# A change to a kernel

A Trainium2 kernel in raw Bass. Each change is traced through the code before it is run; then its result is given, and at the end why.

## The inputs

The reference program's inputs, by name, type and shape:

~~~text
x: float32 [64, 128, 128]
ctx_1024: float32 [64, 77, 128]
fside_BxSxS2_0: float32 [64, 128, 77]
mask_BxSxS2_ff0: float32 [64, 128, 77]
L0_attn_w_qkv: float32 [384, 128]
L0_attn_w_swiglu: float32 [256, 128]
L0_attn_w_out: float32 [128, 128]
L0_xattn_Wq: float32 [128, 128]
L0_xattn_bq: float32 [128]
L0_xattn_Wk: float32 [128, 128]
L0_xattn_bk: float32 [128]
L0_xattn_Wv: float32 [128, 128]
L0_xattn_bv: float32 [128]
L0_xattn_Wo: float32 [128, 128]
L0_xattn_bo: float32 [128]
L0_ffn_router_w: float32 [8, 128]
L0_ffn_expert_bias: float32 [8]
L0_ffn_w1: float32 [8, 256, 128]
L0_ffn_w3: float32 [8, 256, 128]
L0_ffn_w2: float32 [8, 128, 256]
L0_ffn_sw1: float32 [2, 256, 128]
L0_ffn_sw3: float32 [2, 256, 128]
L0_ffn_sw2: float32 [2, 128, 256]
L1_attn_W_in: float32 [128, 512]
L1_attn_b_in: float32 [512]
L1_attn_conv_w: float32 [256, 1, 4]
L1_attn_conv_b: float32 [256]
L1_attn_x_proj_w: float32 [256, 48]
L1_attn_dt_proj_w: float32 [16, 256]
L1_attn_dt_bias: float32 [256]
L1_attn_A_log: float32 [256, 16]
L1_attn_D_param: float32 [256]
L1_attn_W_out: float32 [256, 128]
L1_attn_b_out: float32 [128]
L1_xattn_Wq: float32 [128, 1024]
L1_xattn_bq: float32 [1024]
L1_xattn_Wk: float32 [128, 1024]
L1_xattn_bk: float32 [1024]
L1_xattn_Wv: float32 [128, 1024]
L1_xattn_bv: float32 [1024]
L1_xattn_Wo: float32 [1024, 128]
L1_xattn_bo: float32 [128]
L1_xattn_ln_gamma: float32 [128]
L1_xattn_ln_beta: float32 [128]
L1_ffn_w_gate: float32 [512, 128]
L1_ffn_w_up: float32 [512, 128]
L1_ffn_w_down: float32 [128, 512]
~~~

## The kernel

This version passes the check below. Parts that the changes do not touch are left out, as marked.

~~~python
from contextlib import ExitStack
import numpy as np
import concourse.bass as bass
from concourse import mybir
F32 = mybir.dt.float32
BF16 = mybir.dt.bfloat16
U32 = mybir.dt.uint32
ALU = mybir.AluOpType
ACT = mybir.ActivationFunctionType
AX = mybir.AxisListType
ds = bass.ds
B, T, D = 64, 128, 128
# ... lines 13 to 29 left out
        self.sem = sem
        self.per_pass = per_pass
    def at(self, done, k):
        return done * self.per_pass + k
def behind(i, n):
    return not isinstance(i, int) or i >= n
# ... lines 36 to 43 left out
        self.own, self.own_ctx = [], ExitStack()
# ... lines 45 to 49 left out
        self.own, self.own_ctx = [], ExitStack()
# ... lines 51 to 113 left out
def phase_aft(core):
    nc = core.nc
    x = core.x
    with ExitStack() as ctx:
# ... lines 118 to 142 left out
        v_ps = ps("a_v_ps", [128, GB, 128])
# ... lines 144 to 147 left out
        o_ps = v_ps
# ... lines 149 to 156 left out
        k_ready = sig("a_k_ready")
        q_ready = sig("a_q_ready")
        v_ready = sig("a_v_ready")
# ... lines 160 to 181 left out
        def on(g):
            return 0 <= g < NG
# ... lines 184 to 244 left out
        def _(act):
# ... lines 246 to 256 left out
            def copy_xnT(g):
                act.wait_ge(x_turned.sem, x_turned.at(g, 1))
                if g >= 2:
                    act.wait_ge(v_ready.sem, v_ready.at(g - 2, 1))
                nc.scalar.activation(xnT[:, g % 2, :], turn_ps[:, :], ACT.Copy).then_inc(xnT_ready.sem, 1)
            def square_k(g):
                act.wait_ge(k_ready.sem, k_ready.at(g, 1))
# ... lines 264 to 298 left out
            def copy_yT(g):
# ... lines 300 to 302 left out
                nc.scalar.activation(yT[:, :], turn_ps[:, :], ACT.Copy).then_inc(yT_ready.sem, 1)
# ... lines 304 to 328 left out
        def _(dve):
            def weigh(g):
                dve.wait_ge(w_ready.sem, w_ready.at(g, 1))
                dve.wait_ge(v_ready.sem, v_ready.at(g, 1))
                if g >= 1:
                    dve.wait_ge(kvsum_ready.sem, kvsum_ready.at(g - 1, 1))
                nc.vector.tensor_tensor(w_kv[:, 1, :, :], w_kv[:, 0, :, :], v_ps[:, :, :],
# ... lines 336 to 381 left out
        def _(pe):
# ... lines 383 to 397 left out
            def project_k(g):
# ... lines 399 to 401 left out
                project(g, k_ps, 1, k_ready)
# ... lines 403 to 406 left out
            def project_v(g):
# ... lines 408 to 411 left out
                project(g, v_ps, 2, v_ready)
# ... lines 413 to 471 left out
def phase_cross0(core):
    nc = core.nc
    x = core.x
    heads, dk, quads = 16, 8, 4
    per = heads // quads
    slots, v_slots = 5, 6
    with ExitStack() as ctx:
# ... lines 479 to 492 left out
        k_own = sb("b_k_own", [128, slots, per, S2])
        v_own = sb("b_v_own", [S2, v_slots, per * 128])
        p = sb("b_p", [128, slots, heads, S2])
        pT = sb("b_pT", [S2, per, quads, 128])
# ... lines 497 to 499 left out
        s_ps = ps("b_s_ps", [128, quads, 512])
        turn_ps = ps("b_turn_ps", [128, 2, 512])
        in_ps = ps("b_in_ps", [128, 512])
        c_ps = ps("b_c_ps", [128, 512])[:, 0:128]
        xT_ps, q_ps, k_ps = in_ps[:, 384:512], in_ps[:, 0:128], in_ps[:, 128:128 + S2]
        v_ps = in_ps[0:S2, 256:384]
        y_ps = s_ps[:, quads - 1, 384:512]
        scores = s_ps[:, :, 0:per * S2].rearrange("p r (j s) -> p r j s", s=S2)
        prepared = sig("b_prepared", 2)
# ... lines 509 to 516 left out
        k_ready = sig("b_k_ready")
        v_ready = sig("b_v_ready")
# ... lines 519 to 525 left out
        p_turned = sig("b_p_turned", per)
        pT_ready = sig("b_pT_ready", per)
        mixed = sig("b_mixed", per)
        cT_ready = sig("b_cT_ready")
        y_ready = sig("b_y_ready")
        x_steps = sig("b_x_steps", 2)
        def on(i, k):
            return not isinstance(i, int) or 0 <= i + k < B
        def around(eng, step):
            for i in range(-6, B + 1):
                step(i, i % slots)
        block = ctx.enter_context(nc.Block())
        @block.sync
        def _(sp):
            def load(i, s):
                if behind(i, 1):
                    sp.wait_ge(loaded.sem, loaded.at(i, 0))
                if behind(i, slots):
                    sp.wait_ge(projected.sem, projected.at(i - slots, 1))
                sp.dma_start(ctxT[:, s, :], core.ins["ctxT"][:, ds(i, 1), :].rearrange("p a s -> p (a s)")
                             ).then_inc(loaded.sem, 16)
                if behind(i, slots):
                    sp.wait_ge(side_ready.sem, side_ready.at(i - slots, 1))
                for n, name in enumerate(("fside", "mask")):
                    sp.dma_start(side[:, s, n, :], core.ins[name][ds(i, 1), :, :].rearrange("a t s -> (a t) s")
                                 ).then_inc(loaded.sem, 16)
            for i in range(B):
                load(i, i % slots)
            clear_spent(core, sp)
            sp.wait_ge(core.landed["m"].sem, core.landed["m"].value)
            sp.wait_ge(core.filled.sem, core.filled.value)
        @block.gpsimd
        def _(pool):
            def lower(i, s):
                pool.wait_ge(top_ready.sem, top_ready.at(i, 1))
                nc.gpsimd.tensor_tensor(p[:, s, :, :], p[:, s, :, :],
                                        top[:, s, :].unsqueeze(2).broadcast_to([128, heads, S2]),
                                        ALU.subtract).then_inc(lowered.sem, 1)
            def divide(i, s):
                pool.wait_ge(norm_steps.sem, norm_steps.at(i, 2))
                nc.gpsimd.tensor_tensor(p[:, s, :, :], p[:, s, :, :],
                                        norm[:, s, :].unsqueeze(2).broadcast_to([128, heads, S2]),
                                        ALU.mult).then_inc(p_normed.sem, 1)
            def add_side(i, s):
                pool.wait_ge(loaded.sem, loaded.at(i, 48))
                if behind(i, slots):
                    pool.wait_ge(biased.sem, biased.at(i - slots, 1))
                nc.gpsimd.tensor_tensor(side_sum[:, s, :], side[:, s, 0, :], side[:, s, 1, :],
                                        ALU.add).then_inc(side_ready.sem, 1)
            def add_bo(i, s):
                pool.wait_ge(x_normed.sem, x_normed.at(i, 1))
                nc.gpsimd.tensor_tensor(x[:, ds(i, 1), :].rearrange("p a d -> p (a d)"), xs[:, s, :],
                                        core.w["b_bo"][:, :], ALU.add).then_inc(bo_added.sem, 1)
            def step(i, s):
                if on(i, 3):
                    lower(i + 3, (s + 3) % slots)
                if on(i, 2):
                    divide(i + 2, (s + 2) % slots)
                if on(i, 5):
                    add_side(i + 5, s)
                    add_bo(i + 5, s)
            around(pool, step)
        @block.scalar
        def _(act):
            def normalise(i, s):
                if isinstance(i, int) and i == 0:
                    act.wait_ge(prepared.sem, prepared.at(0, 1))
                if behind(i, slots):
                    act.wait_ge(x_turned.sem, x_turned.at(i - slots, 1))
                    act.wait_ge(bo_added.sem, bo_added.at(i - slots, 1))
                nc.scalar.activation(xs[:, s, :], x[:, ds(i, 1), :].rearrange("p a d -> p (a d)"), ACT.Identity,
                                     bias=shift[:, ds(i, 1)],
                                     scale=core.rstd[:, ds(i, 1)]).then_inc(x_normed.sem, 1)
            def copy_xT(i, s):
                act.wait_ge(x_turned.sem, x_turned.at(i, 1))
                if behind(i, slots):
                    act.wait_ge(projected.sem, projected.at(i - slots, 1))
                nc.scalar.activation(xT[:, s, :], xT_ps, ACT.Copy).then_inc(xT_ready.sem, 1)
            def copy_q(i, s):
                act.wait_ge(projected.sem, projected.at(i, 1))
                if behind(i, slots):
# ... lines 607 to 612 stand in the diff
            def copy_p(i, s, j):
                act.wait_ge(p_turned.sem, p_turned.at(i, j + 1))
                if behind(i, 1):
                    act.wait_ge(mixed.sem, mixed.at(i - 1, j + 1))
                nc.scalar.activation(pT[:, j, :, :], turn_ps[0:S2, j % 2, :].rearrange("p (r t) -> p r t", t=128),
                                     ACT.Copy).then_inc(pT_ready.sem, 1)
            def copy_c(i, s):
                act.wait_ge(mixed.sem, mixed.at(i, per))
                if behind(i, slots):
                    act.wait_ge(y_ready.sem, y_ready.at(i - slots, 1))
# ... lines 623 to 628 stand in the diff
                    copy_xT(i + 5, s)
                for j in range(per):
                    if on(i, 0):
                        copy_p(i, s, j)
                    if j == 1 and on(i, 5):
                        copy_q(i + 5, s)
                if on(i, 3):
                    exp(i + 3, (s + 3) % slots)
                if on(i, 0):
                    copy_c(i, s)
            around(act, step)
            root_of_spread(core, act, "b")
        @block.vector
        def _(dve):
            nc.vector.scalar_tensor_tensor(shift[:, :], core.mean[:, :], -1.0, core.rstd[:, :],
                                           ALU.mult, ALU.mult).then_inc(prepared.sem, 1)
            nc.vector.memset(v_own[:, :, :], 0.0).then_inc(prepared.sem, 1)
            def keys(i, s):
                dve.wait_ge(q_ready.sem, q_ready.at(i, 1))
                if behind(i, slots):
                    dve.wait_ge(scored.sem, scored.at(i - slots, 1))
                nc.vector.scalar_tensor_tensor(
# ... lines 651 to 664 stand in the diff
                if behind(i, slots):
                    dve.wait_ge(p_turned.sem, p_turned.at(i - slots, per))
                nc.vector.tensor_tensor(
                    p[:, s, :, :].rearrange("p (r j) s -> p r j s", r=quads), scores,
                    side_sum[:, s, :].unsqueeze(1).unsqueeze(1).broadcast_to([128, quads, per, S2]),
                    ALU.add).then_inc(biased.sem, 1)
                dve.wait_ge(biased.sem, biased.at(i, 1))
                nc.vector.tensor_reduce(top[:, s, :], p[:, s, :, :], AX.X, ALU.max).then_inc(top_ready.sem, 1)
            def sums(i, s):
                dve.wait_ge(exped.sem, exped.at(i, 1))
                nc.vector.tensor_reduce(norm[:, s, :], p[:, s, :, :], AX.X, ALU.add).then_inc(norm_steps.sem, 1)
                dve.wait_ge(norm_steps.sem, norm_steps.at(i, 1))
                nc.vector.reciprocal(norm[:, s, :], norm[:, s, :]).then_inc(norm_steps.sem, 1)
            def leave(i, s):
                dve.wait_ge(y_ready.sem, y_ready.at(i, 1))
                dve.wait_ge(bo_added.sem, bo_added.at(i, 1))
                here = x[:, ds(i, 1), :].rearrange("p a d -> p (a d)")
                nc.vector.tensor_tensor(here, y_ps, here, ALU.add).then_inc(x_steps.sem, 1)
                dve.wait_ge(x_steps.sem, x_steps.at(i, 1))
                nc.vector.bn_stats(core.stats[:, ds(i, 1), :].rearrange("p a s -> p (a s)"),
                                   here).then_inc(x_steps.sem, 1)
            def step(i, s):
                if on(i, 3):
                    bias_max(i + 3, (s + 3) % slots)
                if on(i, -1):
                    leave(i - 1, (s - 1) % slots)
                if on(i, 2):
# ... lines 692 to 698 stand in the diff
        @block.tensor
        def _(pe):
            def turn_x(i, s):
# ... lines 702 to 707 stand in the diff
                pe.wait_ge(loaded.sem, loaded.at(i, 48))
                nc.tensor.matmul(q_ps, core.w["b_wq"][:, :], xT[:, s, :], start=True, stop=True)
                nc.tensor.matmul(k_ps, core.w["b_wk"][:, :], ctxT[:, s, :], start=True, stop=True)
                nc.tensor.matmul(v_ps, ctxT[:, s, :], core.w["b_wv"][:, :],
                                 start=True, stop=True).then_inc(projected.sem, 1)
            def score(i, s):
                pe.wait_ge(q_ready.sem, q_ready.at(i, 1))
                pe.wait_ge(k_ready.sem, k_ready.at(i, 1))
                if behind(i, 1):
                    pe.wait_ge(biased.sem, biased.at(i - 1, 1))
                if behind(i, 5):
                    pe.wait_ge(x_steps.sem, x_steps.at(i - 5, 1))
                for r in range(quads):
                    rows = slice(32 * r, 32 * r + 32)
                    last = nc.tensor.matmul(s_ps[:, r, 0:per * S2], qT[rows, s, :],
                                            k_own[rows, s, :, :].rearrange("p j s -> p (j s)"),
                                            start=True, stop=True)
                last.then_inc(scored.sem, 1)
            def turn_p(i, s, j):
                if j == 0:
                    pe.wait_ge(p_normed.sem, p_normed.at(i, 1))
                if j >= 2:
                    pe.wait_ge(pT_ready.sem, pT_ready.at(i, j - 1))
                elif behind(i, 1):
                    pe.wait_ge(pT_ready.sem, pT_ready.at(i - 1, j + 3))
                for r in range(quads):
                    last = nc.tensor.transpose(turn_ps[0:S2, j % 2, r * 128:(r + 1) * 128],
                                               p[:, s, per * r + j, :], core.ident[:, :])
                last.then_inc(p_turned.sem, 1)
            def mix(i, s, j):
                if j == 0:
                    pe.wait_ge(v_ready.sem, v_ready.at(i, 1))
                    if behind(i, 1):
                        pe.wait_ge(cT_ready.sem, cT_ready.at(i - 1, 1))
                pe.wait_ge(pT_ready.sem, pT_ready.at(i, j + 1))
                for r in range(quads):
                    cols = slice(32 * r, 32 * r + 32)
                    first = 32 * r + (128 - dk) * j
                    last = nc.tensor.matmul(c_ps[cols, :], v_own[:, i % v_slots, first:first + 32], pT[:, j, r, :],
                                            start=(j == 0), stop=(j == per - 1))
                last.then_inc(mixed.sem, 1)
            def project_out(i, s):
                pe.wait_ge(cT_ready.sem, cT_ready.at(i, 1))
                if on(i, 4):
                    pe.wait_ge(biased.sem, biased.at(i + 4, 1))
                else:
                    pe.wait_ge(x_steps.sem, x_steps.at(i - 1, 1))
                nc.tensor.matmul(y_ps, cT[:, s, :], core.w["b_wo"][:, :],
                                 start=True, stop=True).then_inc(y_ready.sem, 1)
            def step(i, s):
                if on(i, 5):
                    turn_x(i + 5, s)
                if on(i, 0):
                    turn_p(i, s, 0)
                    turn_p(i, s, 1)
                if on(i, 5):
                    project(i + 5, s)
                if on(i, -1):
                    project_out(i - 1, (s - 1) % slots)
                if on(i, 0):
                    mix(i, s, 0)
                    turn_p(i, s, 2)
                    mix(i, s, 1)
                    turn_p(i, s, 3)
                if on(i, 4):
                    score(i + 4, (s + 4) % slots)
                if on(i, 0):
                    mix(i, s, 2)
                    mix(i, s, 3)
            around(pe, step)
def phase_moe(core, block):
    nc = core.nc
    with ExitStack() as ctx:
        table = [ctx.enter_context(nc.sbuf_tensor(f"m_table{n}", [128, TILES], U32)) for n in range(2)]
        core.y_dram = nc.dram_tensor("m_y_scratch", [2 * B * T, D], F32, kind="Internal").ap()
        core.tabled = core.lasting("tabled", 1)
        core.rows_scattered = [core.lasting(f"m_scattered{n}", 128) for n in range(5)]
        core.y_scattered = [core.lasting(f"e_scattered{n}", 32) for n in range(8)]
        route_and_share(core, table, block)
        run_experts(core, table, core.y_dram, block)
def route_and_share(core, table, block):
# ... lines 789 to 791 left out
    slots = 5
    with ExitStack() as ctx:
# ... lines 794 to 859 left out
        core.shared_left = left
# ... lines 861 to 904 left out
        def _(act):
# ... lines 906 to 914 left out
            def double(g):
                act.wait_ge(x_normed.sem, x_normed.at(g, 1))
                nc.scalar.activation(xs[:, g % slots, 1, :, 0:D], xs[:, g % slots, 0, :, 0:D],
                                     ACT.Copy).then_inc(x_doubled.sem, 1)
            def copy_xT(g):
# ... lines 920 to 922 left out
                nc.scalar.activation(xT[:, g % 2, :], turn_ps[:, :], ACT.Copy).then_inc(xT_ready.sem, 1)
# ... lines 924 to 1148 left out
def run_experts(core, table, y_dram, block):
# ... lines 1150 to 1152 left out
    with ExitStack() as ctx:
# ... lines 1154 to 1182 left out
        prepared = sig("e_prepared", 3)
# ... lines 1184 to 1235 left out
        def _(act):
            def copy_xT(t):
# ... lines 1238 to 1240 left out
                nc.scalar.activation(xT[:, t % 2, :], turn_ps[:, t % 2, 0:ET], ACT.Copy).then_inc(xT_ready.sem, 1)
# ... lines 1242 to 1255 left out
        def _(dve):
# ... lines 1257 to 1288 left out
            last.then_inc(prepared.sem, 1)
            dve.wait_ge(prepared.sem, prepared.at(0, 1))
            nc.vector.tensor_tensor(core.conv_bias[:, :], core.tap_sum[:, :], core.w["s_b_in"][:, 0:halves], ALU.mult)
            nc.vector.tensor_tensor(core.early[:, :, :], core.early[:, :, :],
                                    core.w["s_b_in"][:, 0:halves].unsqueeze(2).broadcast_to(
                                        [128, halves, 3]), ALU.mult).then_inc(prepared.sem, 1)
            dve.wait_ge(prepared.sem, prepared.at(0, 2))
# ... lines 1296 to 1346 left out
def phase_scan(core, block):
# ... lines 1348 to 1364 left out
    with ExitStack() as ctx:
# ... lines 1366 to 1460 left out
        core.vp_dram = nc.dram_tensor("c_vp_scratch", [B * S2, 16 * 128], F32, kind="Internal").ap()
        lot_in = [sig(f"s_lot_in{n}", 16) for n in range(lot_slots)]
        core.lot_out = [sig(f"s_lot_out{n}", 16) for n in range(stages)]
# ... lines 1464 to 1679 left out
        def _(act):
# ... lines 1681 to 1696 left out
            def copy_xT(g, s):
# ... lines 1698 to 1702 left out
                nc.scalar.activation(xT[:, :, taps - 1:], f0_ps.rearrange("p (b t) -> p b t", t=T),
                                     ACT.Copy).then_inc(xT_ready.sem, 1)
# ... lines 1705 to 1728 left out
            def copy_proj(g, s):
# ... lines 1730 to 1733 left out
                nc.scalar.activation(bc_rows[:, :], f0_ps[rows_bc, :], ACT.Copy).then_inc(proj_copied.sem, 1)
                nc.scalar.activation(dtT[0:rank, :], f0_ps[rows_dt, :], ACT.Copy).then_inc(proj_copied.sem, 1)
# ... lines 1736 to 1800 left out
            def take_lot(unit):
# ... lines 1802 to 1806 left out
                nc.scalar.activation(stage[0:lot_width(j), unit % stages, :], f_ps[0:lot_width(j), bank_of(unit), :],
                                     ACT.Copy).then_inc(lot_taken.sem, 1)
# ... lines 1809 to 1815 left out
            def take_keys(k):
                act.wait_ge(keys_ready.sem, keys_ready.at(0, k + 1))
                act.wait_ge(bias_ready.sem, bias_ready.at(0, 1))
                for m in range(2):
                    last = nc.scalar.activation(quad_of(wqk, k, m), state[:, m, :], ACT.Copy)
                last.then_inc(keys_taken.sem, 1)
            def take_values(k):
                act.wait_ge(values_ready.sem, values_ready.at(0, k + 1))
                act.wait_ge(offset_ready.sem, offset_ready.at(0, 1))
                for m in range(2):
                    last = nc.scalar.activation(quad_of(wvo, k, m), y_ps[:, m, :], ACT.Copy)
                last.then_inc(values_taken.sem, 1)
            def take_bias():
                act.wait_ge(bias_ready.sem, bias_ready.at(0, 1))
                for m in range(2):
                    last = nc.scalar.activation(core.key_bias[:, fold_blocks * m:fold_blocks * (m + 1)],
                                                decay[:, m, 1, 0:fold_blocks], ACT.Copy)
# ... lines 1833 to 1838 left out
            nc.scalar.activation(core.w["c_bo"][:, :], f1_ps[:, 0:128], ACT.Copy).then_inc(offset_taken.sem, 1)
# ... lines 1840 to 2193 left out
def phase_cross1(core):
    nc = core.nc
    x = core.x
    heads, dk, banks = 16, 64, 4
    per = heads // banks
# ... lines 2199 to 2203 left out
    with ExitStack() as ctx:
# ... lines 2205 to 2237 left out
        scores = s_ps[:, :, 0:per * S2].rearrange("p r (j s) -> p r j s", s=S2)
# ... lines 2239 to 2266 left out
        def on(i):
            return 0 <= i < B
# ... lines 2269 to 2380 left out
        def _(act):
            def take_x(i):
# ... lines 2383 to 2385 left out
                nc.scalar.activation(xT[:, i % xT_slots, :], f_ps[:, x_no[i] % 2, 0:128],
                                     ACT.Copy, bias=1.0).then_inc(front_taken.sem, 1)
# ... lines 2388 to 2401 left out
            def exp(i):
                act.wait_ge(lowered.sem, lowered.at(i, 1))
                nc.scalar.activation(p[:, i % p_slots, :, :], p[:, i % p_slots, :, :], ACT.Exp,
                                     scale=dk ** -0.5).then_inc(exped.sem, 1)
            def copy_p(i, r):
# ... lines 2407 to 2409 left out
                if r < 2:
                    nc.scalar.activation(pT[:, i % 2, 4 * r:4 * r + 4, :],
                                         turn_ps[:, r, :].rearrange("p (c t) -> p c t", t=128),
                                         ACT.Copy).then_inc(pT_ready.sem, 1)
                else:
                    nc.scalar.activation(pT[:, i % 2, lumps - 2, :], turn_ps[:, 0, 0:128], ACT.Copy)
                    nc.scalar.activation(pT[0:last_lump, i % 2, lumps - 1, :], turn_ps[0:last_lump, 0, 128:256],
                                         ACT.Copy).then_inc(pT_ready.sem, 1)
# ... lines 2418 to 2432 left out
        def _(dve):
# ... lines 2434 to 2453 left out
            def lower(i):
# ... lines 2455 to 2457 left out
                nc.vector.tensor_tensor(
                    p[:, i % p_slots, :, :].rearrange("p (r j) s -> p r j s", r=banks), scores,
                    top[:, :].rearrange("p (r j) -> p r j", r=banks).unsqueeze(3).broadcast_to(
                        [128, banks, per, S2]), ALU.subtract).then_inc(lowered.sem, 1)
# ... lines 2462 to 2544 left out
        def _(pe):
# ... lines 2546 to 2566 left out
            def score(i):
# ... lines 2568 to 2573 left out
                for r in range(banks):
                    last = nc.tensor.matmul(scores[:, r, :, :], xT[:, i % xT_slots, :],
                                            k[:, g % 2, per * r:per * (r + 1), S2 * e:S2 * (e + 1)],
# ... lines 2577 to 2619 left out
def phase_quantised(core):
# ... lines 2621 to 2626 left out
    with ExitStack() as ctx:
# ... lines 2628 to 2684 left out
        def on(k, d, count=pairs):
            return 0 <= k + d < count
# ... lines 2687 to 2731 left out
        def _(act):
# ... lines 2733 to 2748 left out
            def copy_x(g):
# ... lines 2750 to 2752 left out
                nc.scalar.activation(xqT[:, g % 2, :, :].rearrange("p b t -> p (b t)"), xT_ps,
                                     ACT.Copy).then_inc(xT_ready.sem, 1)
# ... lines 2755 to 2766 left out
            def copy_h(k, e):
# ... lines 2768 to 2770 left out
                nc.scalar.activation(hqT[:, e, :], hT_ps[e], ACT.Copy).then_inc(hT_ready.sem, 1)
# ... lines 2772 to 2932 left out
        core = Core(nc, ctx, ins, out)
        core.x = core.sb("x", [128, B, 128])
        core.stats = core.sb("stats", [128, B, 6])
        core.mean = core.sb("mean", [128, B])
        core.rstd = core.sb("rstd", [128, B])
        core.stat_gap = core.sb("stat_gap", [128, B])
        core.stat_root = core.sb("stat_root", [128, B])
        core.stat_turn = core.sb("stat_turn", [128, B])
        core.minus_half = core.sb("minus_half", [128, B])
        core.euler = core.sb("euler", [128, 32])
        core.ln_eps = core.sb("ln_eps", [128, 1])
        core.neg_rate = core.sb("neg_rate", [128, 2, 16])
        core.rms_eps = core.sb("rms_eps", [128, 2 * GB])
        core.key_bias = core.sb("key_bias", [128, 16])
        core.decay_rate = core.sb("s_decay_rate", [128, 2, 16])
        core.tap_sum = core.sb("s_tap_sum", [128, 2])
        core.conv_bias = core.sb("s_conv_bias", [128, 2])
        core.early = core.sb("s_early", [128, 2, 3])
        core.skip_w = core.sb("s_skip_w", [128, 2, 128])
        core.folded = ctx.enter_context(nc.semaphore("folded"))
        core.rooted = ctx.enter_context(nc.semaphore("rooted"))
        core.rows_dram = nc.dram_tensor("m_rows_scratch", [FILLS * 128 * FILL_ROWS, ROW], F32, kind="Internal").ap()
        core.filled = Landed(ctx.enter_context(nc.semaphore("filled")), FILLS)
        core.x_early = [Landed(ctx.enter_context(nc.semaphore(f"x_early{g}")), 1) for g in range(EARLY)]
        core.w = {}
        core.landed = {phase: Landed(ctx.enter_context(nc.semaphore(f"weights_{phase}")), len(names))
                       for phase, names in WEIGHTS.items()}
# ... lines 2960 to 2967 left out
        core.fill = layer0.enter_context(nc.sbuf_tensor("fill", [128, FILL_ROWS, ROW], F32))
        core.ident, core.upper = core.w["ident"], core.w["upper"]
# ... lines 2970 to 2977 left out
        core.ident16 = core.sb("q_ident16", [128, 128], BF16)
        core.ternary = core.sb("q_ternary", [128, 3, 512], BF16)
        core.w_mean = core.sb("q_w_mean", [128, 3])
        core.whole = core.sb("q_whole", [128, 1])
# ... lines 2982 to 2987 left out
        self.sem = sem
# ... lines 2989 to 3080 left out
~~~

## The check

Each version is built for the chip and then run in the instruction-level simulator with its race detector on. The run must end, and the outputs must be finite and agree with the reference within bounds. A version can fail by a data race, a semaphore race, a deadlock, NaN or inf, wrong values, a read of memory that it has not written, or a refusal by the build. The simulator fills memory that was never written with NaN and refuses most reads of bytes that still belong to an earlier tile.

## Change 1, to the kernel above

~~~diff
--- before.py
+++ after.py
@@ -607,6 +607,15 @@
                     act.wait_ge(scored.sem, scored.at(i - slots, 1))
                 nc.scalar.activation(qT[:, s, :], q_ps, ACT.Identity,
                                      bias=core.w["b_bq"][:, 0:1]).then_inc(q_ready.sem, 1)
+            def values(i, s):
+                if i == 0:
+                    act.wait_ge(prepared.sem, prepared.at(0, 2))
+                if behind(i, v_slots):
+                    act.wait_ge(mixed.sem, mixed.at(i - v_slots, per))
+                act.wait_ge(k_ready.sem, k_ready.at(i, 1))
+                own = v_own[:, i % v_slots, :].rearrange("p (j r c) -> p j r c", j=per, r=quads)[:, :, :, 0:dk]
+                nc.scalar.activation(own, v_ps.rearrange("p (r j c) -> p j r c", r=quads, j=per),
+                                     ACT.Copy).then_inc(v_ready.sem, 1)
             def exp(i, s):
                 act.wait_ge(lowered.sem, lowered.at(i, 1))
                 nc.scalar.activation(p[:, s, :, :], p[:, s, :, :], ACT.Exp).then_inc(exped.sem, 1)
@@ -623,6 +632,8 @@
                 nc.scalar.activation(cT[:, s, :], c_ps, ACT.Identity,
                                      bias=core.w["b_bv"][:, 0:1]).then_inc(cT_ready.sem, 1)
             def step(i, s):
+                if on(i, 4):
+                    values(i + 4, (s + 4) % slots)
                 if on(i, 6):
                     normalise(i + 6, (s + 1) % slots)
                 if on(i, 5):
@@ -651,14 +662,6 @@
                     k_own[:, s, :, :], k_ps.unsqueeze(1).broadcast_to([128, per, S2]),
                     core.w["b_bk"][:, :], core.w["head_mask"][:, :].unsqueeze(2).broadcast_to([128, per, S2]),
                     ALU.add, ALU.mult).then_inc(k_ready.sem, 1)
-            def values(i, s):
-                if i == 0:
-                    dve.wait_ge(prepared.sem, prepared.at(0, 2))
-                if behind(i, v_slots):
-                    dve.wait_ge(mixed.sem, mixed.at(i - v_slots, per))
-                own = v_own[:, i % v_slots, :].rearrange("p (j r c) -> p j r c", j=per, r=quads)[:, :, :, 0:dk]
-                nc.vector.tensor_copy(own, v_ps.rearrange("p (r j c) -> p j r c", r=quads, j=per)
-                                      ).then_inc(v_ready.sem, 1)
             def bias_max(i, s):
                 dve.wait_ge(scored.sem, scored.at(i, 1))
                 dve.wait_ge(side_ready.sem, side_ready.at(i, 1))
@@ -692,7 +695,6 @@
                     sums(i + 2, (s + 2) % slots)
                 if on(i, 5):
                     keys(i + 5, s)
-                    values(i + 5, s)
             around(dve, step)
             dve.wait_ge(x_steps.sem, x_steps.at(B - 1, 2))
             finish_statistics(core, dve, "b")
@@ -702,6 +704,7 @@
                 pe.wait_ge(x_normed.sem, x_normed.at(i, 1))
                 if behind(i, 1):
                     pe.wait_ge(v_ready.sem, v_ready.at(i - 1, 1))
+                    pe.wait_ge(k_ready.sem, k_ready.at(i - 1, 1))
                 nc.tensor.transpose(xT_ps, xs[:, s, :], core.ident[:, :]).then_inc(x_turned.sem, 1)
             def project(i, s):
                 pe.wait_ge(xT_ready.sem, xT_ready.at(i, 1))
~~~

### Trace

**Step 1. The diff, hunk by hunk.**
- Scalar, new `values`: waits `prepared`, `mixed`, `k_ready`; reads `v_ps` (bank of `in_ps`); writes `v_own[:, i % 6]`; increments `v_ready`.
- Scalar `step`: `values(i + 4)` now comes first.
- Vector: `values` removed with its `prepared` and `mixed` waits.
- Vector `step`: the `values(i + 5)` call after `keys(i + 5)` goes.
- Tensor `turn_x`: adds a wait on `k_ready.at(i - 1, 1)`.

**Step 2. Operand legality.** `v_own` is `[S2, 6, 512]`. With j=4 and r=4, c is 32, and `[:, :, :, 0:dk]` leaves `[S2, 4, 4, 8]` with steps 128, 32, 1. The input, `v_ps` as `p (r j c)` with r=4, j=4, c=8, becomes `[S2, 4, 4, 8]` with steps 8, 32, 1. Both have the partition in dim 0 and three free dims, and the shapes agree. The output lands in SBUF. The Trainium skill's PSUM page lets ScalarE read PSUM at element-aligned addresses, and its ScalarE page lists a plain copy among the engine's work and copy as a filler in every table set. The names `prepared`, `mixed`, `k_ready`, `v_ready`, `v_slots`, `per` and `quads` are in the enclosing scope. The operand is legal.

**Step 3. Is the memset of `v_own` ordered before the new writer and PE's reads?** The vector engine runs `memset(v_own[:, :, :], 0.0).then_inc(prepared.sem, 1)` as the second of two increments on one in-order queue. `if i == 0: act.wait_ge(prepared.sem, prepared.at(0, 2))` waits for both. `values(0)` is called at i=-4 and is the first scalar write to any slot, so slots 1 to 5 inherit the wait through the scalar queue. PE reads zero columns as well as written ones in `v_own[:, i % v_slots, first:first + 32]`, for instance columns 360 to 391 for j=3, r=0. `pe.wait_ge(v_ready.sem, v_ready.at(i, 1))` follows a scalar instruction that came after the memset wait, so those zeros are ordered too.

**Step 4. Counts.** `on(i, 4)` holds for i=-4 to 59, giving `values(0)` to `values(63)`: 64 increments, as before. All come from one engine, so each wait has one producer. `turn_x(1)` at PE step -4 needs `v_ready` 1 and `k_ready` 1; `turn_x(63)` at step 58 needs 63 of each. `mix(63)` needs 64, delivered at scalar step 59. The counts agree.

**Step 5. Reuse of a `v_own` slot.** `values(6)` at scalar step 2 writes slot 0 and waits `mixed.at(0, 4)`, the end of `mix(0, 3)` at PE step 0. `values(34)` waits `mixed.at(28, 4)`, and `values(63)` waits `mixed.at(57, 4)`. The wait moved with the write, so the old readers are finished.

**Step 6. Can two engines meet in the `in_ps` bank?** It holds `xT_ps`, `q_ps`, `k_ps` and `v_ps`, and the Trainium skill's PSUM page says that two different engines in one bank and quadrant collide, reads included. The chain for row n is followed.
- `turn_x(n)` writes `xT_ps`; `copy_xT(n)` waits `x_turned`; `project(n)` waits `xT_ready`.
- `copy_q(n)` waits `projected`, and `keys(n)` waits `q_ready.at(n, 1)`, so the scalar read of `q_ps` ends before the vector read of `k_ps`.
- `values(n)` waits `k_ready.at(n, 1)`, so the vector read ends before the scalar read of `v_ps`.
- `turn_x(n + 1)` waits `v_ready` and `k_ready` of n, so both reads end before PE writes again.

Between `copy_q(n)` and `values(n)` the scalar queue holds `copy_p`, `exp` and `copy_c`, which touch `turn_ps`, `p` and `c_ps`. After `values(n)` comes `normalise`, on SBUF, then `copy_xT(n + 1)` behind `x_turned`. The bank is handed on by a semaphore at each change of engine.

**Step 7. Did PE lose an ordering when `v_ready` moved?** Formerly `v_ready(n)` also proved that the vector engine had run `keys(n)` and all before it. Now `act.wait_ge(k_ready...)` inside `values` and the added wait in `turn_x` carry the same proof; only the old `tensor_copy` itself is missing from it. Nothing drops out on this side.

**Step 8. Did the vector engine lose one with the `mixed` wait?** Its remaining writes are checked at a middle trip.
- `k_own` slot: `keys` waits `scored.at(i - slots, 1)`.
- `p` slot: `bias_max` waits `p_turned.at(i - slots, per)`. The transposes waited `p_normed`, so the pool's `divide` of that old row, which reads `norm`, is over; its `lower`, which reads `top`, is over because `exp` and `sums` stood behind `lowered` before that `divide`.
- `x`, from `y_ps`: `leave` waits `y_ready` and `bo_added`.

None of these rested on `mixed(i - 6)`.

**Step 9. Can the new head-of-step wait close a cycle?** Scalar step i starts on `k_ready(i + 4)`, made at vector step i-1 after `bias_max(i + 2)`, `leave(i - 2)` and `sums(i + 1)`.
- `bias_max(i + 2)` needs `scored(i + 2)`, from PE step i-2, and `side_ready`.
- `leave(i - 2)` needs `project_out(i - 2)` in PE step i-1. That needs `cT_ready(i - 2)`, last in scalar step i-2, and `biased(i + 2)`, which `bias_max` has already given.
- Ahead of it in PE step i-1 stand `turn_x(i + 4)`, needing `v_ready(i + 3)` from the head of scalar step i-1; two `turn_p(i - 1)`, needing `pT_ready(i - 2, 3)` and `(i - 2, 4)` and `p_normed(i - 1)`; and `project(i + 4)`, needing `copy_xT(i + 4)` of scalar step i-1.
- `sums(i + 1)` needs `exp(i + 1)` of scalar step i-2.
- `keys(i + 4)` needs `copy_q(i + 4)`, in scalar step i-1 after `copy_p(i - 1, 0)` and `(i - 1, 1)`. Those need only the two `turn_p` above and `mixed` of row i-2.

Every dependence points at scalar step i-1 or earlier. The other wait, `mixed.at(i - 2, 4)`, is PE step i-2, whose `mix(i - 2, 3)` needs a `copy_p` of scalar step i-2.

**Step 10. First and last trips.** At i=-5 the scalar engine runs `normalise(1)`, `copy_xT(0)`, `copy_q(0)`; PE runs `turn_x(0)` and `project(0)`; the vector engine runs `keys(0)`. At i=-4 `values(0)` finds `k_ready` 1 and `prepared` 2, which releases `turn_x(1)`. At i=59 `values(63)` needs `keys(63)` of vector step 58, present through `on(58, 5)`. From i=60 on no `values` is called and no `turn_x` waits. The ends drain without a missing increment.

**Step 11. Left out.** How `clear_spent` and `sig` recycle semaphores is not printed; the diff adds no semaphore and alters no total.

**Step 12. Weighing.** The riskiest new access is the scalar read of `v_ps` in the bank where the vector engine reads `k_ps`. `act.wait_ge(k_ready.sem, k_ready.at(i, 1))` closes it, and the waits in `turn_x` close the side towards PE. The lag of 4 makes the new wait fall on an earlier step of every other engine, so no deadlock is expected. The forecast is a pass.

Verdict before the run: it passes the check (chance of passing: 93 in 100).

### Result

The version passed the check. It also gave the right result on a Trainium2 chip.

## Why change 1 passed

A near version failed with a data race:

~~~text
PsumBankConflict: PSUM bank conflict (core 0): DVE READ(b_in_ps) and the earlier Activation READ(b_in_ps) both use PSUM bank 6, partitions 0-31, and nothing orders them: the earlier instruction is Activation instruction #393 and engine DVE is only synchronized with Activation instructions through #392.
Prior Instruction I-3250 : ACT Activation wait:S[b_prepared]>=2 out=[dt.float32@b_v_own_set:[[3072, 77], [32, 16], [1, 8]]] in=[dt.float32@b_in_ps_set+256:[[512, 77], [8, 4], [32, 4], [1, 8]], 0, 1, 0] func=ActivationFunctionType.Copy  update:S[b_v_ready]++1
[cut]
~~~

From that version to this one:

~~~diff
--- before.py
+++ after.py
@@ -613,4 +613,5 @@
                 if behind(i, v_slots):
                     act.wait_ge(mixed.sem, mixed.at(i - v_slots, per))
+                act.wait_ge(k_ready.sem, k_ready.at(i, 1))
                 own = v_own[:, i % v_slots, :].rearrange("p (j r c) -> p j r c", j=per, r=quads)[:, :, :, 0:dk]
                 nc.scalar.activation(own, v_ps.rearrange("p (r j c) -> p j r c", r=quads, j=per),
@@ -632,4 +633,6 @@
                                      bias=core.w["b_bv"][:, 0:1]).then_inc(cT_ready.sem, 1)
             def step(i, s):
+                if on(i, 4):
+                    values(i + 4, (s + 4) % slots)
                 if on(i, 6):
                     normalise(i + 6, (s + 1) % slots)
@@ -641,6 +644,4 @@
                     if j == 1 and on(i, 5):
                         copy_q(i + 5, s)
-                if on(i, 5):
-                    values(i + 5, s)
                 if on(i, 3):
                     exp(i + 3, (s + 3) % slots)
~~~

The delicate place is the one PSUM bank behind `in_ps`: `keys` reads `k_ps` on VectorE, and `values` now reads `v_ps` on ScalarE. The deciding rule comes from the PSUM skill page and is enforced by the message: two different engines must not access one bank and quadrant at once, two reads included, whatever the columns. In the kernel before the change both reads stood on VectorE, so no second engine was involved. `copy_q` on ScalarE was ordered before `keys` by `q_ready`.

Here `act.wait_ge(k_ready.sem, k_ready.at(i, 1))` starts the ScalarE read only after `keys(i)` has completed. The next row cannot reach the bank early, since `turn_x` waits for both `v_ready` and `k_ready` of the row before.

The near version lacked that wait in `values`. Its message names Activation instruction #393, waiting only on `b_prepared` and reading `b_in_ps` at +256: `values(0)`. VectorE was synchronised only through #392, likely `copy_q(0)` by way of `q_ready`. The VectorE instruction is cut from the message; it is likely `keys(0)`, the only VectorE reader of `in_ps` left. The near version on the chip: not run. The skill page measured this read pairing as a collision on trn2.

The trace in hindsight. The forecast was right. Step 6 decided it, by following `q_ready`, `k_ready` and then `v_ready` with `k_ready` through the bank, and step 12 named the pair that the near version's message most likely shows. The recounts hold: 64 calls for i=-4 to 59, columns 360 to 391, `mixed.at(57, 4)` for row 63, and in step 9 `biased(i + 2)` and `v_ready(i + 3)`. The patterns of step 2 match the message's `[8, 4], [32, 4], [1, 8]`. The passing run settles the deadlock doubt of step 9 and the recycling that step 11 left open as unprinted; the correct result on the chip agrees. No verdict rested on a guess.

To carry over. When a read of a shared PSUM bank moves to another engine, check that a semaphore orders it against every remaining access of that bank and quadrant, reads of other columns included. The old engine's program order no longer covers it.
